# A change to a kernel

A Trainium2 kernel in raw Bass. Each change is traced through the code before it is run; then its result is given, and at the end why.

## The inputs

From the reference program:

~~~python
kernel_name = 'mk_vit_tower_postln_d1_tok_img256_r4_55465c'
~~~

The reference program's inputs, by name, type and shape:

~~~text
x: float32 [4, 1, 1024, 64]
L0_tok_d_gamma_batched: float32 [1024, 1024]
L0_tok_Wq: float32 [64, 64]
L0_tok_bq: float32 [64]
L0_tok_Wk: float32 [64, 64]
L0_tok_bk: float32 [64]
L0_tok_Wv: float32 [64, 64]
L0_tok_bv: float32 [64]
L0_tok_Wo: float32 [64, 64]
L0_tok_bo: float32 [64]
L0_tok_prelu_a: float32 []
L0_attn_W_in: float32 [64, 256]
L0_attn_b_in: float32 [256]
L0_attn_W_conv: float32 [128, 128]
L0_attn_b_conv: float32 [128]
L0_attn_A_log: float32 [128, 16]
L0_attn_W_bc: float32 [128, 32]
L0_attn_b_bc: float32 [32]
L0_attn_W_dt: float32 [128, 128]
L0_attn_b_dt: float32 [128]
L0_attn_W_out: float32 [128, 64]
L0_attn_b_out: float32 [64]
L0_ffn_route_id: int32 [64]
L0_ffn_Wi: float32 [128, 64]
L0_ffn_bi: float32 [128]
L0_ffn_Wr: float32 [2, 16, 128, 128]
L0_ffn_br: float32 [2, 16, 128]
L0_ffn_Ws: float32 [2, 1, 128, 128]
L0_ffn_bs: float32 [2, 1, 128]
L0_ffn_Wo: float32 [64, 128]
L0_ffn_bo: float32 [64]
~~~

## The kernel

This version passes the check below. Parts that the changes do not touch are left out, as marked.

~~~python
from collections import namedtuple
from contextlib import ExitStack
import concourse.bass as bass
from concourse import mybir
F32 = mybir.dt.float32
BF16 = mybir.dt.bfloat16
I32 = mybir.dt.int32
ALU = mybir.AluOpType
ACT = mybir.ActivationFunctionType
AX = mybir.AxisListType
P = 128
IMAGES = 4
T = 1024
D = 64
INNER = 128
STATES = 16
HID = 128
EXPERTS = 16
LAYERS = 2
HALF = T // 2
TILES = T // P
GROUPS = 64
GROUPS_IMG = GROUPS // IMAGES
GROUP = T // GROUPS_IMG
STEPS = STATES
# ... lines 26 to 34 left out
TOTAL = 2 * STATES * IMAGES
# ... lines 36 to 40 left out
FIRST_WORK_USES, WORK_USES = 12, 22
# ... lines 42 to 44 left out
USE_YT, USE_OUT1, USE_VAR1, USE_F0, USE_L1, USE_L2, USE_OUT2, USE_VAR2, USE_ROWS = 0, 2, 3, 4, 6, 8, 10, 11, 12
TAIL_USES = 13
TAIL_SETUP = 3
EARLY, LATE = 0, 1
RESIDUAL, REST, WHOLE = range(3)
TAIL_FILL = {
# ... lines 51 to 54 left out
    (14, LATE): ((USE_OUT2, REST),), (15, LATE): ((USE_VAR2, WHOLE),), (17, EARLY): ((USE_ROWS, WHOLE),),
}
ACT_TAIL = {4: USE_OUT1, 5: USE_VAR1, 6: USE_F0, 7: USE_F0 + 1, 14: USE_OUT2, 15: USE_VAR2, 17: USE_ROWS}
DVE_TAIL = {2: USE_YT, 3: USE_YT + 1, 6: USE_VAR1, 8: USE_L1, 11: USE_L1 + 1, 12: USE_L2, 13: USE_L2 + 1, 16: USE_VAR2}
TAIL_FROM = {
    USE_OUT1: (USE_YT, USE_YT + 1), USE_L1: (USE_F0,), USE_L1 + 1: (USE_F0 + 1,), USE_L2: (USE_L1,),
    USE_L2 + 1: (USE_L1 + 1,), USE_OUT2: (USE_L2, USE_L2 + 1),
}
# ... lines 63 to 71 stand in the diff
BIAS_ROWS = 96
BIAS_STEPS = 6
PACK = [
    ("w_q", D), ("w_k", P), ("wvb", P), ("wo_tok", D), ("w_main_t", 2 * D), ("w_conv", INNER), ("b_main", 1),
    ("b_conv", 1), ("bo_tok", 1), ("prelu_a", 1), ("eps", 1), ("a_log", STATES),
    ("ident", P), ("w_gate", INNER), ("b_gate", 1), ("w_bc", 2 * STATES), ("b_bc", 1),
    ("w_dt", INNER), ("b_dt", 1), ("w_out_t", INNER), ("b_out", 1), ("w_i", HID), ("b_i", 1),
# ... lines 79 to 86 left out
def vit_layer(nc, xT, gammaT, packed, routed_w, route, out):
    with ExitStack() as ctx:
# ... lines 89 to 97 left out
        group_w = sb("group_w", [P, GROUPS_IMG, LAYERS, HID])
# ... lines 99 to 106 left out
        onehot = sb("onehot", [BIAS_ROWS, GROUPS], BF16)
        bias_w = sb("bias_w", [BIAS_ROWS, LAYERS * HID], BF16)
        route_ok = sb("route_ok", [1, 2, GROUPS])
        route_x = sb("route_x", [1, GROUPS], I32)
        w_out_c = sb("w_out_c", [P, D])
        w_o_c = sb("w_o_c", [P, D])
# ... lines 113 to 131 left out
        y_t = sb("y_t", [P, T])
        ln_x = sb("ln_x", [P, HALF])
        ln_q = sb("ln_q", [P, HALF])
        h1T = sb("h1T", [P, HALF])
        ln_y = sb("ln_y", [P, HALF])
        res = sb("res", [P, HALF])
        f = sb("f", [P, T])
        yg = f
# ... lines 140 to 145 left out
        acc_y = ps("acc_y", [P, T])
        slot = ps("decay", [P, T])
        work = ps("work", [P, T])
        acc_r = ps("acc_r", [P, HALF])
        tail = ps("tail", [P, HALF])
        bc_dram = nc.dram_tensor("bc_dram", (IMAGES, 2 * STATES, T), F32, kind="Internal").ap()
        def const(name, rows=P, row0=0):
            at, cols = PACK_AT[name]
            return pack[row0:row0 + rows, at:at + cols]
        ident = const("ident")
# ... lines 156 to 167 left out
        s_rt = sem("route_steps")
# ... lines 169 to 171 left out
        s_gw = [sem(f"group_weights_loaded_{g}") for g in range(2)]
        work_full = sem("work_full")
        work_read = sem("work_read")
        tail_full = sem("tail_full")
        tail_read = sem("tail_read")
# ... lines 177 to 180 left out
        half_y_read = [sem(f"y_of_half_{g}_read") for g in range(2)]
# ... lines 182 to 185 left out
        half_out = [sem(f"normed_of_half_{g}_ready") for g in range(2)]
# ... lines 187 to 196 left out
        s_bias = sem("biases_split")
# ... lines 198 to 209 left out
        scan_done = sem("half_scans_done")
        c_loaded = [sem(f"c_row_loaded_{i}") for i in range(3)]
        hc_ready = sem("halves_of_hc_ready")
        hc_used = sem("halves_of_hc_used")
        y_read = sem("y_read")
        ln_sq = sem("ln_squared")
        ln_log = sem("ln_log_steps")
        ln_out = sem("ln_out")
        rows_ready = sem("rows_ready")
        stored = sem("out_stored")
        PHASES = range(-1, IMAGES + 2)
        def parts(p, n):
            k = STEPS * p + n
            if 0 <= p < IMAGES and p in SPLIT:
                return [(2 * k, 2 * k + 1), (2 * k + 1, 2 * k + 2)]
            return [(2 * k, 2 * k + 2)]
        def last_steps(p, n, i):
# ... lines 227 to 235 stand in the diff
            head = p + 1 if p + 1 < IMAGES else None
            following = p + 2 if p + 2 < IMAGES else None
            return head, following, STEPS * p + n
        def scanned(k):
            return 0 <= k < STEPS * IMAGES
# ... lines 241 to 276 left out
        def gate_at(b):
            if b == 0:
                return slot, slot_full, slot_read, 8
            return work, work_full, work_read, work_use(b, 18)
        def dt_use(b):
            return work_use(b, 10 if b == 0 else 20)
# ... lines 283 to 293 stand in the diff
            _, full, _, before = tail_at(b, use)
            return full, before + 1
        def tail_taken(b, use):
            _, _, read, before = tail_at(b, use)
            return read, before + 1
        block = ctx.enter_context(nc.Block())
        @block.sync
        def _(sp):
            sp.dma_start(x_in[0:D, :], xT[0]).then_inc(s_x, 16)
            sp.dma_start(gam[:, 0, :], gammaT[0:P, :]).then_inc(s_gam[0], 16)
            for j in range(1, TILES):
                sp.dma_start(gam[:, j, :], gammaT[j * P:(j + 1) * P, :]).then_inc(s_gam[j], 16)
            sp.dma_start(expert_w[:, :, 0:EXPERTS, :], routed_w).then_inc(s_rw, 16)
            sp.wait_ge(first_full, 4)
            sp.dma_start(x_in[0:D, :], xT[1]).then_inc(s_x, 16)
            def rows(k, row0):
# ... lines 310 to 312 left out
                first, s = HALF * (n // TILES), 2 * (n % TILES)
# ... lines 314 to 317 left out
            def load_c(k):
                if k >= 3:
                    sp.wait_ge(hc_ready, 2 * (k - 2))
                sp.dma_start(into(c_row, k), rows(k, STATES)).then_inc(c_loaded[k % 3], 16)
            def load_b(k):
                b, n = k // STEPS, k % STEPS
                if n == 0:
                    sp.wait_ge(bc_stored, 64 * (b + 1))
                if k >= 3:
                    for q in begun(2 * (k - 3), 2 * (k - 2)):
                        sp.wait_ge(*ub_made(q))
                sp.dma_start(into(b_row, k), rows(k, 0)).then_inc(b_loaded[k % 3], 16)
# ... lines 330 to 333 left out
            def load_group(b, g):
                if b >= 1:
                    sp.wait_ge(*tail_filled(b - 1, USE_L2 + g // 8))
                sp.dma_start(group_w[:, g, :, :].unsqueeze(2), expert_w[:, :, bass.ds(chosen[g], 1), :])\
                    .then_inc(s_gw[g // 8], 16)
            def load_late_group(g):
# ... lines 340 to 345 stand in the diff
                    if head is not None and n == 11:
                        sp.wait_ge(side_read, side_use(head, SIDE_BC) + 1)
                        for i in range(4):
                            sp.dma_start(bc_dram[head, :, i * 256:(i + 1) * 256], bc[32 * i:32 * i + 32, :])\
# ... lines 350 to 354 left out
                    if n == STEPS - 1 and p + 3 < IMAGES:
                        if head == 0:
                            sp.wait_ge(next_full, 4)
                        else:
                            sp.wait_ge(side_full, side_use(head, SIDE_K1) + 1)
                        sp.dma_start(x_in[0:D, :], xT[p + 3]).then_inc(s_x, 16)
# ... lines 361 to 363 left out
                    if 0 <= p < ALONE and 4 <= n < 12:
                        if p == 0 and n == 4:
                            sp.wait_ge(s_rt, 6)
                            sp.wait_ge(s_cw, 3)
                        for g in (2 * n - 8, 2 * n - 7):
                            look_up_group(p, g)
# ... lines 370 to 383 stand in the diff
                    first = g * HALF + i * HALF // 2
                    sp.dma_start(out[ALONE, first:first + HALF // 2, :].rearrange("(c t) d -> t c d", t=P),
                                 half_res[g].rearrange("p (c i d) -> p i c d", d=D, i=2)[:, i, :, :]).then_inc(stored, 16)
            sp.wait_ge(stored, 32 * ALONE + 64)
        @block.tensor
        def _(pe):
# ... lines 390 to 393 left out
            nc.tensor.matmul(tail[:, 0:D], const("wvb", D), const("wo_tok", D), start=True, stop=True)\
                .then_inc(tail_full, 1)
            def folded_weights():
                pe.wait_ge(tail_read, 1)
                nc.tensor.matmul(tail[:, 192:192 + INNER], const("w_main_t"), const("w_conv"), start=True, stop=True)
                nc.tensor.matmul(tail[:, 320:321], const("w_conv"), const("b_main"), start=True, stop=True)\
                    .then_inc(tail_full, 1)
            def keep_warm(bank, times):
                for _ in range(times):
                    nc.tensor.matmul(bank[:, 0:2 * INNER], gam[:, 0, 0:P], gam[:, 0, 0:2 * INNER], start=True, stop=True)
            def keys(i, bank):
                return nc.tensor.matmul(bank, const("w_k"), x_in[:, i * HALF:(i + 1) * HALF], start=True, stop=True)
            def queries(bank):
                for i in range(2):
                    mm = nc.tensor.matmul(bank[D * i:D * i + D, :], const("w_q"), x_in[:, i * HALF:(i + 1) * HALF],
                                          start=True, stop=True)
                return mm
            def values(bank):
                for c in range(TILES):
                    mm = nc.tensor.matmul(bank[:, c * D:(c + 1) * D], x_in[:, c * P:(c + 1) * P], wvo[:, :],
# ... lines 414 to 434 left out
            def side_projection(b, use):
                pe.wait_ge(side_read, side_use(b, use))
                if use == SIDE_Q:
                    pe.wait_ge(s_x, 16 * (b + 2))
                    mm = queries(acc_r)
                elif use == SIDE_V:
                    mm = values(acc_r)
                else:
                    mm = keys(use == SIDE_K1, acc_r[:, :])
# ... lines 444 to 458 left out
            def retention(b, j):
# ... lines 460 to 465 left out
                for i in range(2):
                    mm = nc.tensor.matmul(acc_r[D * i:D * i + D, :], v_sb[:, j, :],
# ... lines 468 to 486 left out
            def from_xc(b):
                pe.wait_ge(work_read, conv_use(b) + 2)
                for i in range(4):
                    mm = nc.tensor.matmul(acc_r[32 * i:32 * i + 32, 0:256], const("w_bc"),
# ... lines 491 to 497 left out
            def states_out(q):
# ... lines 499 to 503 left out
                if job.state == 0 and job.image:
                    pe.wait_ge(y_read, job.image)
                for c in range(job.halves * TILES // 2):
                    at, to = job.at % 6 * HALF + c * P, job.first + c * P
                    mm = nc.tensor.matmul(acc_y[:, to:to + P], hc[:, at:at + P], ident,
                                          start=(job.state == 0 and c % 4 == 0), stop=(job.state == STATES - 1),
                                          is_transpose=True, skip_group_check=True)
                mm.then_inc(hc_used, job.halves)
            def begin_tail(b, use):
                _, _, read, before = tail_at(b, use)
                pe.wait_ge(read, before)
            def residual(b, use):
                begin_tail(b, use)
                source = hT[:, b % 2, :] if use == USE_OUT1 else h1T[:, :]
                nc.tensor.matmul(tail_at(b, use)[0], const("centre"), source, start=True, stop=False,
# ... lines 519 to 576 stand in the diff
                                     skip_group_check=True)
            def half_layer(g, layer, i, bank, columns):
                if layer == 0:
                    pe.wait_ge(s_lw[g], 16 * 8)
                pe.wait_ge(half_f_ready[g][i], F_IN if layer == 0 else F_L1)
                first = GROUPS_IMG * ALONE + 8 * g + 4 * i
                nc.tensor.matmul(bank[:, columns].rearrange("p (g t) -> p g t", t=GROUP),
# ... lines 584 to 586 left out
                for e in range(4):
                    at = columns.start + e * GROUP
                    mm = nc.tensor.matmul(bank[:, at:at + GROUP], late_w[:, 8 * g + 4 * i + e, layer, :],
                                          half_f[g][:, (4 * i + e) * GROUP:(4 * i + e + 1) * GROUP],
                                          start=False, stop=True, skip_group_check=True)
                mm.then_inc(half_full[g], 1)
            def half_tail(g, part):
                bank_a, bank_b, bank_c = half_banks(g)
# ... lines 595 to 604 stand in the diff
                            at = g * HALF + i * HALF // 2 + c * P
                            mm = nc.tensor.transpose(bank[:, c * P:(c + 1) * P], y_t[:, at:at + P], ident)
                        mm.then_inc(full, 1)
                if part == "out1":
                    for i in range(2):
                        pe.wait_ge(half_f_ready[g][i], F_YG)
                        mm = nc.tensor.matmul(bank_c[D * i:D * i + D, chunk(0)], w_out_c[:, :], half_f[g][:, chunk(i)],
                                              start=False, stop=True, skip_group_check=True)
                    mm.then_inc(full, 1)
                if part == "var1":
                    pe.wait_ge(half_sq[g], 1)
                    nc.tensor.matmul(bank_a[:, chunk(0)], const("average"), half_q[g], start=True, stop=True)\
                        .then_inc(full, 1)
                if part == "f":
                    pe.wait_ge(half_out[g], 1)
                    for i, bank in enumerate((bank_a, bank_b)):
                        nc.tensor.matmul(bank[:, chunk(0)], const("w_i", D, D * i), half_h1[g][D * i:D * i + D, :],
                                         start=True, stop=True).then_inc(full, 1)
                if part == "layer1":
                    half_layer(g, 0, 0, bank_a, chunk(0))
                    half_layer(g, 0, 1, bank_b, chunk(0))
                    nc.tensor.matmul(bank_c[:, chunk(0)], const("centre"), half_h1[g], start=True, stop=False,
                                     skip_group_check=True)
# ... lines 628 to 630 left out
                if part == "out2":
                    for i in range(2):
                        pe.wait_ge(half_f_ready[g][i], F_L2)
                        mm = nc.tensor.matmul(bank_c[D * i:D * i + D, chunk(0)], w_o_c[:, :], half_f[g][:, chunk(i)],
# ... lines 635 to 638 left out
                    nc.tensor.matmul(bank_b[:, chunk(0)], const("average"), half_q[g], start=True, stop=True)\
                        .then_inc(full, 1)
                if part == "rows":
                    pe.wait_ge(half_out[g], 2)
                    for c in range(TILES // 4):
                        mm = nc.tensor.transpose(bank_a[:, c * P:(c + 1) * P], half_y[g][:, c * P:(c + 1) * P], ident)
                    mm.then_inc(full, 1)
            def centred_weights():
                pe.wait_ge(tail_read, 2)
# ... lines 648 to 652 left out
                mm = nc.tensor.matmul(tail[:, 257:258], const("centre"), const("b_o"), start=True, stop=True)
                mm.then_inc(tail_full, 1)
# ... lines 655 to 658 left out
            for p in range(-1, IMAGES):
                for n in range(STEPS):
                    head, following, k = step_of(p, n)
                    for b, m in last_steps(p, n, 0):
                        last_part(b, m, EARLY)
                    if head is not None and n + 1 < TILES:
                        scores(head, n + 1)
# ... lines 666 to 681 stand in the diff
                                half_tail(0, HALF_PE[2 * n + i])
                    if head is not None and n == 9:
                        conv_product(head)
                    if head is not None and n == 10:
# ... lines 686 to 692 left out
                    if p != ALONE:
                        for b, m in last_steps(p, n, 0):
                            last_part(b, m, LATE)
                    if head is not None and n == 9:
                        gate_product(head)
                    if p == -1 and n == 8:
# ... lines 699 to 727 stand in the diff
        def _(act):
            act.dma_start(pack[:, 0:PACK_FIRST], packed[:, 0:PACK_FIRST]).then_inc(s_pack, 16)
            act.dma_start(pack[:, PACK_FIRST:], packed[:, PACK_FIRST:]).then_inc(s_pack2, 16)
            act.preload_act_table_set("natural_log_exp_and_others")
            act.dma_start(route_i[:, :], route.partition_broadcast(BIAS_ROWS)).then_inc(s_route, 16)
            act.wait_ge(s_pack, 16)
            nc.scalar.activation(neg_a[:, :], const("a_log"), ACT.Exp).then_inc(s_ea, 1)
            at = PACK_AT["bo_tok"][0]
            nc.scalar.activation(neg_ba[:, :], pack[:, at:at + 2], ACT.Copy, scale=-1.0).then_inc(s_neg, 1)
# ... lines 737 to 750 left out
            def fill_slot(q):
# ... lines 752 to 757 left out
                for at, halves in ((job.at, 1), (job.at + 1, 1)) if in_halves else ((job.at, job.halves),):
                    if at + halves > 2:
                        act.wait_ge(scan_done, at + halves - 2)
                    first = job.first + (at - job.at) * HALF
# ... lines 762 to 809 left out
            def gates(b):
                pair, full, read, before = gate_at(b)
                if b >= 2:
                    act.wait_ge(*tail_taken(b - 2, USE_YT + 1))
                for i in range(2):
                    at = slice(i * HALF, (i + 1) * HALF)
                    act.wait_ge(full, before + i + 1)
                    nc.scalar.activation(gate[:, b % 2, at], pair[:, at], ACT.Silu, bias=const("b_gate")).then_inc(read, 1)
            def softplus_parts(b):
                if b >= 2:
                    act.wait_ge(decay_ready, 2 * STEPS * (b - 1))
                    act.wait_ge(u_ready, b - 1)
                for i in range(2):
                    act.wait_ge(work_full, dt_use(b) + i + 1)
                    at = slice(i * HALF, (i + 1) * HALF)
                    nc.scalar.activation(delta[:, b % 2, at], work[:, at], ACT.Abs, bias=const("b_dt")).then_inc(sp_step, 1)
                    nc.scalar.activation(work[:, at], work[:, at], ACT.Relu, bias=const("b_dt")).then_inc(sp_step, 1)
            def softplus_curve(b):
                act.wait_ge(sp_step, 6 * b + 4)
# ... lines 829 to 842 stand in the diff
                    if count:
                        act.wait_ge(ln_out, count)
                    bias = b_c[:, 0:1] if use == USE_OUT1 else b_c[:, 1:2]
                    nc.scalar.activation(ln_q[:, :], bank[:, :], ACT.Square, bias=bias).then_inc(ln_sq, 1)
                    nc.scalar.activation(ln_x[:, :], bank[:, :], ACT.Identity, bias=bias)\
                        .then_inc(tail_taken(b, use)[0], 1)
                if use in (USE_VAR1, USE_VAR2):
                    count = 2 * b + (use == USE_VAR2)
                    act.wait_ge(*tail_filled(b, use))
                    nc.scalar.activation(bank[:, :], bank[:, :], ACT.Ln, bias=const("eps")).then_inc(ln_log, 1)
                    act.wait_ge(ln_log, 2 * count + 1)
                    nc.scalar.activation(bank[:, :], bank[:, :], ACT.Exp, scale=-0.5).then_inc(ln_log, 1)
                if use == USE_ROWS:
                    act.wait_ge(*tail_filled(b, use))
                    if b:
                        act.wait_ge(stored, 32 * b)
                    nc.scalar.activation(res[:, :], bank[:, :], ACT.Copy).then_inc(rows_ready, 1)
                    act.wait_ge(rows_ready, b + 1)
                    act.sem_inc(tail_taken(b, use)[0], 1)
                if use in RELUS:
                    i = (use - USE_L1) % 2
                    act.wait_ge(*tail_filled(b, use))
                    nc.scalar.activation(f[:, i * HALF:(i + 1) * HALF], bank[:, :], ACT.Relu)\
                        .then_inc(tail_taken(b, use)[0], 1)
                if use in (USE_F0, USE_F0 + 1):
                    i = use - USE_F0
                    act.wait_ge(*tail_filled(b, use))
                    nc.scalar.activation(f[:, i * HALF:(i + 1) * HALF], bank[:, :], ACT.Relu, bias=const("b_i"))\
                        .then_inc(tail_taken(b, use)[0], 1)
            def half_tail(g, part):
                bank_a, bank_b, bank_c = half_banks(g)
                full = half_full[g]
                if part == "y":
                    act.wait_ge(hc_used, 2 * STEPS * ALONE + STATES * (g + 1))
                    if g == 0:
                        act.wait_ge(*tail_filled(ALONE - 1, USE_YT + 1))
                    for i in range(2):
                        columns = slice(g * HALF + i * HALF // 2, g * HALF + (i + 1) * HALF // 2)
                        nc.scalar.activation(y_t[:, columns], acc_y[:, columns], ACT.Copy).then_inc(half_y_read[g], 1)
                if part in ("square1", "square2"):
                    second = part == "square2"
                    act.wait_ge(full, FULL_OUT2 if second else FULL_OUT1)
                    nc.scalar.activation(half_q[g], bank_c[:, chunk(0)], ACT.Square, bias=b_c[:, second:second + 1])\
                        .then_inc(half_sq[g], 1)
                    if second:
                        act.wait_ge(half_out[g], 1)
                    nc.scalar.activation(half_x[g], bank_c[:, chunk(0)], ACT.Identity, bias=b_c[:, second:second + 1])\
                        .then_inc(half_x_ready[g], 1)
                if part in ("log1", "log2"):
                    second = part == "log2"
                    bank = bank_b if second else bank_a
                    act.wait_ge(full, FULL_VAR2 if second else FULL_VAR1)
                    nc.scalar.activation(bank[:, chunk(0)], bank[:, chunk(0)], ACT.Ln, bias=const("eps"))\
                        .then_inc(half_log[g], 1)
                    act.wait_ge(half_log[g], 3 if second else 1)
                    nc.scalar.activation(bank[:, chunk(0)], bank[:, chunk(0)], ACT.Exp, scale=-0.5)\
                        .then_inc(half_log[g], 1)
                if part == "f":
                    for i, bank in enumerate((bank_a, bank_b)):
                        if g == 0 or i == 0:
                            act.wait_ge(full, FULL_F + i)
                            nc.scalar.activation(half_f[g][:, chunk(i)], bank[:, chunk(0)], ACT.Relu, bias=const("b_i"))\
                                .then_inc(half_f_ready[g][i], 1)
                if part in ("layer1", "layer2"):
                    second = part == "layer2"
                    for i, bank in enumerate((bank_a, bank_b)):
                        if g == 0 or i == 1:
                            act.wait_ge(full, (FULL_L2 if second else FULL_L1) + i)
                            nc.scalar.activation(half_f[g][:, chunk(i)], bank[:, chunk(second)], ACT.Relu)\
                                .then_inc(half_f_ready[g][i], 1)
                if part == "rows":
                    act.wait_ge(full, FULL_ROWS)
                    nc.scalar.activation(half_res[g], bank_a[:, chunk(0)], ACT.Copy).then_inc(half_rows[g], 1)
            first_evictions()
            for p in PHASES:
                for n in range(STEPS):
# ... lines 919 to 921 left out
                    for i, (start, end) in enumerate(parts(p, n)):
# ... lines 923 to 938 left out
                        if i == 0 and following is not None and head > 0 and n in SIDE_AT:
                            side_eviction(head, SIDE_AT[n])
                        for q in ended(start, end):
                            if JOBS[q].halves == 1 and JOBS[q].first == 0:
# ... lines 943 to 958 stand in the diff
                half_tail(1, "layer2")
                half_tail(1, "square2")
                half_tail(1, "log2")
                half_tail(1, "rows")
            end_of_program()
        @block.gpsimd
        def _(pool):
            def combine_weights():
# ... lines 967 to 973 left out
                for layer in range(LAYERS):
                    w = expert_w[:, layer, 0:EXPERTS, :]
                    nc.gpsimd.tensor_tensor(w, w, expert_w[:, layer, EXPERTS, :].unsqueeze(1)
                                            .broadcast_to([P, EXPERTS, HID]), ALU.add).then_inc(s_cw, 1)
# ... lines 978 to 1008 left out
        def _(dve):
# ... lines 1010 to 1116 left out
            def weight_scores(b, j):
# ... lines 1118 to 1124 left out
                if TILES * b + j >= 2:
                    dve.wait_ge(gv_done, TILES * b + j - 1)
# ... lines 1127 to 1134 left out
            def step_sizes(b):
                dve.wait_ge(sp_step, 6 * b + 6)
                for i in range(2):
                    at = slice(i * HALF, (i + 1) * HALF)
                    nc.vector.tensor_tensor(delta[:, b % 2, at], work[:, at], delta[:, b % 2, at], ALU.add)\
                        .then_inc(delta_ready, 1)
                dve.wait_ge(delta_ready, 2 * b + 2)
                dve.sem_inc(work_read, 2)
            def inputs(b):
# ... lines 1144 to 1151 stand in the diff
                    _, _, read, before = gate_at(b)
# ... lines 1153 to 1159 stand in the diff
                        .then_inc(tail_taken(b, use)[0], 1)
                if use in (USE_VAR1, USE_VAR2):
                    count = 2 * b + (use == USE_VAR2)
                    dve.wait_ge(ln_log, 2 * count + 2)
                    if use == USE_VAR1 and b:
                        dve.wait_ge(*tail_filled(b - 1, USE_OUT2))
                    if use == USE_VAR2 and b:
                        dve.wait_ge(*tail_filled(b - 1, USE_ROWS))
                    nc.vector.tensor_tensor(h1T[:, :] if use == USE_VAR1 else ln_y[:, :], ln_x[:, :], bank[:, :],
                                            ALU.mult).then_inc(ln_out, 1)
                    dve.wait_ge(ln_out, count + 1)
                    dve.sem_inc(tail_taken(b, use)[0], 1)
            def half_tail(g, part):
                bank_a, bank_b, bank_c = half_banks(g)
                full = half_full[g]
                if part == "y":
                    for i, bank in enumerate((bank_a, bank_b)):
                        dve.wait_ge(full, FULL_Y + i)
                        at = g * HALF + i * HALF // 2
                        nc.vector.tensor_tensor(half_f[g][:, chunk(i)], gate[:, ALONE % 2, at:at + HALF // 2],
                                                bank[:, chunk(0)], ALU.mult).then_inc(half_f_ready[g][i], 1)
                if part in ("var1", "var2"):
                    second = part == "var2"
                    bank = bank_b if second else bank_a
                    dve.wait_ge(half_log[g], 4 if second else 2)
                    dve.wait_ge(half_x_ready[g], 1 + second)
                    nc.vector.tensor_tensor((half_y if second else half_h1)[g], half_x[g], bank[:, chunk(0)], ALU.mult)\
                        .then_inc(half_out[g], 1)
                if part == "f":
                    dve.wait_ge(full, FULL_F + 1)
                    nc.vector.tensor_scalar(half_f[g][:, chunk(1)], bank_b[:, chunk(0)], const("b_i"), 0.0, ALU.add, ALU.max)\
                        .then_inc(half_f_ready[g][1], 1)
                if part in ("layer1", "layer2"):
                    second = part == "layer2"
                    dve.wait_ge(full, FULL_L2 if second else FULL_L1)
                    nc.vector.tensor_scalar(half_f[g][:, chunk(0)], bank_a[:, chunk(second)], 0.0, None, ALU.max)\
                        .then_inc(half_f_ready[g][0], 1)
            for p in PHASES:
                for n in range(STEPS):
# ... lines 1199 to 1205 left out
                    for i, (start, end) in enumerate(parts(p, n)):
                        for q in ended(start, end):
                            if q:
                                scan_job(q)
# ... lines 1210 to 1215 stand in the diff
                        prelu(head)
                    if head == 0 and n == 11:
                        next_evictions((0, 1, 2))
                    if head is not None and n == 12:
                        step_sizes(head)
                    if head is not None and n == 13:
# ... lines 1222 to 1224 left out
                    if p != ALONE:
                        for b, m in last_steps(p, n, 0):
                            last_part(b, m)
                    if p == -1 and n == 8:
                        routes()
                        centred_weights()
                        split_biases()
# ... lines 1232 to 1237 stand in the diff
                half_tail(1, "layer2")
                half_tail(1, "var2")
            end_of_program()
def kernel(**inputs):
# ... lines 1242 to 1286 left out
    for layer in range(LAYERS):
# ... lines 1288 to 1309 left out
~~~

## The check

Each version is built for the chip and then run in the instruction-level simulator with its race detector on. The run must end, and the outputs must be finite and agree with the reference within bounds. A version can fail by a data race, a semaphore race, a deadlock, NaN or inf, wrong values, a read of memory that it has not written, or a refusal by the build. The simulator fills memory that was never written with NaN and refuses most reads of bytes that still belong to an earlier tile. The race detector takes semaphore waits and drains, with what follows from them, as order. Queue order serves between TensorE's matmuls and transposes, except in the row-tile case below; on another engine it does not order a compute instruction's write after an earlier compute instruction's read, whatever the distance. It also counts as data races, when nothing orders them, two engines on one PSUM bank and 32-partition quadrant, reads included; two matmuls from different row tiles of one tiling mode into one bank and quadrant; and two Pool instructions in which different Q7 cores both read or both write the same 16 partitions, the cores being counted from each operand's start partition. A wait on an engine's compute instruction covers its earlier compute instructions. Most reads of SBUF or PSUM bytes last written under another tensor's name are refused, padding included.

## Change 1, to the kernel above

~~~diff
--- before.py
+++ after.py
@@ -63,9 +63,23 @@
 ALONE = IMAGES - 1
 LAST_STEPS = 19
 RELUS = (USE_L1, USE_L1 + 1, USE_L2, USE_L2 + 1)
-HALF_PE = {20: "y", 21: "out1", 22: "var1", 24: "f", 25: "layer1", 27: "layer2", 28: "out2", 29: "var2", 31: "rows"}
-HALF_ACT = {20: "y", 22: "square1", 23: "log1", 24: "f", 26: "layer1", 28: "layer2", 29: "square2", 30: "log2", 31: "rows"}
-HALF_DVE = {21: "y", 23: "var1", 30: "var2"}
+BESIDE = ALONE - 1
+BESIDE_TAIL = (USE_YT, USE_OUT1, USE_F0, USE_L1, USE_L2, USE_OUT2, USE_VAR2, USE_ROWS)
+BESIDE_WORK = (USE_YT + 1, USE_VAR1, USE_F0 + 1, USE_L1 + 1, USE_L2 + 1)
+BESIDE_PE = {
+    5: (USE_YT, USE_YT + 1), 7: (USE_OUT1,), 9: (USE_VAR1,), 12: (USE_F0, USE_F0 + 1), 14: (USE_L1,), 15: (USE_L1 + 1,),
+    16: (USE_L2,), 17: (USE_L2 + 1,), 19: (USE_OUT2,), 21: (USE_VAR2,), 24: (USE_ROWS,),
+}
+BESIDE_Y = 3
+BESIDE_ACT = {
+    7: (USE_OUT1,), 9: (USE_VAR1,), 12: (USE_F0, USE_F0 + 1), 14: (USE_L1,), 15: (USE_L1 + 1,), 16: (USE_L2,),
+    17: (USE_L2 + 1,), 19: (USE_OUT2,), 21: (USE_VAR2,), 24: (USE_ROWS,),
+}
+BESIDE_DVE = {5: (USE_YT,), 6: (USE_YT + 1,), 11: (USE_VAR1,), 23: (USE_VAR2,)}
+BESIDE_STORE = 13
+HALF_PE = {21: "y", 22: "out1", 24: "var1", 27: "f", 29: "layer1", 31: "layer2"}
+HALF_ACT = {19: "y", 22: "square1", 24: "log1", 27: "f", 29: "layer1", 31: "layer2"}
+HALF_DVE = {21: "y", 26: "var1"}
 FULL_Y, FULL_OUT1, FULL_VAR1, FULL_F, FULL_L1, FULL_L2, FULL_OUT2, FULL_VAR2, FULL_ROWS = 1, 3, 4, 5, 7, 9, 11, 12, 13
 F_YG, F_IN, F_L1, F_L2 = 1, 2, 3, 4
 WARM_FROM, WARM_TO = 2, 20
@@ -227,9 +241,7 @@
             steps = []
             if i == 0 and 0 <= p - 2 < ALONE - 1 and n + STEPS < LAST_STEPS:
                 steps.append((p - 2, n + STEPS))
-            if p == ALONE:
-                steps += [(p - 1, m) for m in range(LAST_STEPS) if 2 + 8 * m // 5 == 2 * n + i]
-            elif i == 0 and 0 <= p - 1 < ALONE:
+            if i == 0 and 0 <= p - 1 < BESIDE:
                 steps.append((p - 1, n))
             return steps
         def step_of(p, n):
@@ -283,11 +295,16 @@
         def side_use(b, use):
             return use if b == 0 else 1 + SIDE_USES * (b - 1) + use
         def tail_at(b, use):
+            if b == BESIDE and use in BESIDE_WORK:
+                return (work[:, 0:HALF], work_full, work_read,
+                        FIRST_WORK_USES + WORK_USES * ALONE + BESIDE_WORK.index(use))
+            if b == BESIDE:
+                return tail[:, :], tail_full, tail_read, TAIL_SETUP + TAIL_USES * b + BESIDE_TAIL.index(use)
             return tail[:, :], tail_full, tail_read, TAIL_SETUP + TAIL_USES * b + use
         def half_banks(g):
             if g == 0:
                 return work[:, 0:HALF], work[:, HALF:T], acc_r[:, :]
-            return slot[:, HALF:T], tail[:, :], work[:, HALF:T]
+            return slot[:, HALF:T], tail[:, :], slot[:, 0:HALF]
         def chunk(i):
             return slice(i * HALF // 2, (i + 1) * HALF // 2)
         def tail_filled(b, use):
@@ -340,6 +357,11 @@
                 sp.wait_ge(work_read, work_use(ALONE, 2 * TILES))
                 sp.dma_start(late_w[:, g, :, :].unsqueeze(2), expert_w[:, :, bass.ds(chosen[g], 1), :])\
                     .then_inc(s_lw[g // 8], 16)
+            def store_rows(b):
+                sp.wait_ge(rows_ready, b + 1)
+                for g in range(2):
+                    sp.dma_start(out[b, g * HALF:(g + 1) * HALF, :].rearrange("(c t) d -> t c d", t=P),
+                                 res[:, :].rearrange("p (c i d) -> p i c d", d=D, i=2)[:, g, :, :]).then_inc(stored, 16)
             for p in PHASES:
                 for n in range(STEPS):
                     head, following, k = step_of(p, n)
@@ -370,14 +392,11 @@
                     if 0 <= p < ALONE and n >= 12:
                         for g in range(4 * n - 48, 4 * n - 44):
                             load_group(p, g)
-                    for i in range(len(parts(p, n))):
-                        for b, m in last_steps(p, n, i):
-                            if m == LAST_STEPS - 1:
-                                sp.wait_ge(rows_ready, b + 1)
-                                for g in range(2):
-                                    sp.dma_start(out[b, g * HALF:(g + 1) * HALF, :].rearrange("(c t) d -> t c d", t=P),
-                                                 res[:, :].rearrange("p (c i d) -> p i c d", d=D, i=2)[:, g, :, :])\
-                                        .then_inc(stored, 16)
+                    for b, m in last_steps(p, n, 0):
+                        if m == LAST_STEPS - 1:
+                            store_rows(b)
+                    if p == ALONE and n == BESIDE_STORE:
+                        store_rows(BESIDE)
             for g in range(2):
                 sp.wait_ge(half_rows[g], 1)
                 for i in range(2):
@@ -519,58 +538,65 @@
                                  skip_group_check=True)
             def last_part(b, n, half_step):
                 for use, part in TAIL_FILL.get((n, half_step), ()):
-                    bank = tail_at(b, use)[0]
                     if part == RESIDUAL:
                         residual(b, use)
-                        continue
-                    if part == WHOLE:
-                        begin_tail(b, use)
-                    if use in (USE_YT, USE_YT + 1):
-                        i = use - USE_YT
-                        pe.wait_ge(y_read, b + 1)
-                        for c in range(4 * i, 4 * i + 4):
-                            mm = nc.tensor.transpose(bank[:, (c % 4) * P:(c % 4 + 1) * P], y_t[:, c * P:(c + 1) * P],
-                                                     ident)
-                    elif use in (USE_OUT1, USE_OUT2):
-                        weights, source = (w_out_c, yg) if use == USE_OUT1 else (w_o_c, f)
-                        for i in range(2):
-                            mm = nc.tensor.matmul(bank[D * i:D * i + D, :], weights[:, :],
-                                                  source[:, i * HALF:(i + 1) * HALF],
-                                                  start=False, stop=True, skip_group_check=True)
-                    elif use in (USE_VAR1, USE_VAR2):
-                        pe.wait_ge(ln_sq, 2 * b + (1 if use == USE_VAR1 else 2))
-                        mm = nc.tensor.matmul(bank[:, :], const("average"), ln_q[:, :], start=True, stop=True)
-                    elif use in (USE_F0, USE_F0 + 1):
-                        i = use - USE_F0
-                        pe.wait_ge(ln_out, 2 * b + 1)
-                        mm = nc.tensor.matmul(bank[:, :], const("w_i", D, D * i), h1T[D * i:D * i + D, :],
-                                              start=True, stop=True)
-                    elif use in (USE_L1, USE_L1 + 1, USE_L2, USE_L2 + 1):
-                        layer, i = (use - USE_L1) // 2, (use - USE_L1) % 2
-                        if b == 0 and use == USE_L1:
-                            pe.wait_ge(s_bias, BIAS_STEPS)
-                            pe.wait_ge(s_rt, 3)
-                        if layer == 0:
-                            pe.wait_ge(s_gw[i], 16 * 8 * (b + 1))
-                        first = GROUPS_IMG * b + 8 * i
-                        nc.tensor.matmul(bank[:, :].rearrange("p (g t) -> p g t", t=GROUP),
-                                         bias_w[:, layer * HID:(layer + 1) * HID],
-                                         onehot[:, first:first + 8].unsqueeze(2).broadcast_to([BIAS_ROWS, 8, GROUP]),
-                                         start=True, stop=False, skip_group_check=True)
-                        for g in range(8 * i, 8 * i + 8):
-                            mm = nc.tensor.matmul(bank[:, (g % 8) * GROUP:(g % 8 + 1) * GROUP], group_w[:, g, layer, :],
-                                                  f[:, g * GROUP:(g + 1) * GROUP], start=False, stop=True,
-                                                  skip_group_check=True)
-                    elif use == USE_ROWS:
-                        pe.wait_ge(ln_out, 2 * b + 2)
-                        for c in range(TILES // 2):
-                            mm = nc.tensor.transpose(bank[:, c * P:(c + 1) * P], ln_y[:, c * P:(c + 1) * P], ident)
-                    mm.then_inc(tail_filled(b, use)[0], 1)
+                    else:
+                        fill_tail(b, use, part)
+            def fill_tail(b, use, part):
+                bank = tail_at(b, use)[0]
+                if part == WHOLE and use in (USE_OUT1, USE_OUT2):
+                    residual(b, use)
+                elif part == WHOLE:
+                    begin_tail(b, use)
+                if b == BESIDE:
+                    for source in TAIL_FROM.get(use, ()):
+                        pe.wait_ge(*tail_taken(b, source))
+                if use in (USE_YT, USE_YT + 1):
+                    i = use - USE_YT
+                    pe.wait_ge(y_read, b + 1)
+                    for c in range(4 * i, 4 * i + 4):
+                        mm = nc.tensor.transpose(bank[:, (c % 4) * P:(c % 4 + 1) * P], y_t[:, c * P:(c + 1) * P],
+                                                 ident)
+                elif use in (USE_OUT1, USE_OUT2):
+                    weights, source = (w_out_c, yg) if use == USE_OUT1 else (w_o_c, f)
+                    for i in range(2):
+                        mm = nc.tensor.matmul(bank[D * i:D * i + D, :], weights[:, :],
+                                              source[:, i * HALF:(i + 1) * HALF],
+                                              start=False, stop=True, skip_group_check=True)
+                elif use in (USE_VAR1, USE_VAR2):
+                    pe.wait_ge(ln_sq, 2 * b + (1 if use == USE_VAR1 else 2))
+                    mm = nc.tensor.matmul(bank[:, :], const("average"), ln_q[:, :], start=True, stop=True)
+                elif use in (USE_F0, USE_F0 + 1):
+                    i = use - USE_F0
+                    pe.wait_ge(ln_out, 2 * b + 1)
+                    mm = nc.tensor.matmul(bank[:, :], const("w_i", D, D * i), h1T[D * i:D * i + D, :],
+                                          start=True, stop=True)
+                elif use in (USE_L1, USE_L1 + 1, USE_L2, USE_L2 + 1):
+                    layer, i = (use - USE_L1) // 2, (use - USE_L1) % 2
+                    if b == 0 and use == USE_L1:
+                        pe.wait_ge(s_bias, BIAS_STEPS)
+                        pe.wait_ge(s_rt, 3)
+                    if layer == 0:
+                        pe.wait_ge(s_gw[i], 16 * 8 * (b + 1))
+                    first = GROUPS_IMG * b + 8 * i
+                    nc.tensor.matmul(bank[:, :].rearrange("p (g t) -> p g t", t=GROUP),
+                                     bias_w[:, layer * HID:(layer + 1) * HID],
+                                     onehot[:, first:first + 8].unsqueeze(2).broadcast_to([BIAS_ROWS, 8, GROUP]),
+                                     start=True, stop=False, skip_group_check=True)
+                    for g in range(8 * i, 8 * i + 8):
+                        mm = nc.tensor.matmul(bank[:, (g % 8) * GROUP:(g % 8 + 1) * GROUP], group_w[:, g, layer, :],
+                                              f[:, g * GROUP:(g + 1) * GROUP], start=False, stop=True,
+                                              skip_group_check=True)
+                elif use == USE_ROWS:
+                    pe.wait_ge(ln_out, 2 * b + 2)
+                    for c in range(TILES // 2):
+                        mm = nc.tensor.transpose(bank[:, c * P:(c + 1) * P], ln_y[:, c * P:(c + 1) * P], ident)
+                mm.then_inc(tail_filled(b, use)[0], 1)
             def half_residual(g, bank):
                 if g == 0:
                     pe.wait_ge(side_read, side_use(ALONE, SIDE_BC) + 1)
                 else:
-                    pe.wait_ge(half_out[0], 2)
+                    pe.wait_ge(scan_done, TOTAL - 1)
                 for i in range(2):
                     nc.tensor.matmul(bank[D * i:D * i + D, chunk(0)], const("centre", D, D * g)[:, D * g:D * g + D],
                                      hT[D * g:D * g + D, ALONE % 2, chunk(i)], start=True, stop=False,
@@ -595,10 +621,10 @@
                 full = half_full[g]
                 if part == "y":
                     if g == 0:
-                        pe.wait_ge(work_read, FIRST_WORK_USES + WORK_USES * ALONE)
+                        pe.wait_ge(*tail_taken(BESIDE, BESIDE_WORK[-1]))
                     else:
                         pe.wait_ge(scan_done, TOTAL)
-                        pe.wait_ge(tail_read, TAIL_SETUP + TAIL_USES * ALONE)
+                        pe.wait_ge(*tail_taken(BESIDE, BESIDE_TAIL[-1]))
                     for i, bank in enumerate((bank_a, bank_b)):
                         pe.wait_ge(half_y_read[g], 1 + i)
                         for c in range(TILES // 4):
@@ -666,16 +692,17 @@
                     if head is not None and n < TILES:
                         retention(head, n)
                     for i, (start, end) in enumerate(parts(p, n)):
-                        if i:
-                            for b, m in last_steps(p, n, i):
-                                last_part(b, m, EARLY)
                         if p == ALONE and WARM_FROM <= 2 * n + i < WARM_TO:
                             keep_warm(work[:, HALF:T], 1)
+                        if p == ALONE and 2 * n + i >= 22:
+                            if 2 * n + i == 22:
+                                pe.wait_ge(half_y_read[0], 2)
+                            keep_warm(acc_y, 1)
                         for q in ended(start - 4, end - 4):
                             states_out(q)
                         if p == ALONE:
-                            for b, m in last_steps(p, n, i):
-                                last_part(b, m, LATE)
+                            for use in BESIDE_PE.get(2 * n + i, ()):
+                                fill_tail(BESIDE, use, WHOLE)
                             if 2 * n + i in HALF_PE:
                                 if HALF_PE[2 * n + i] == "y":
                                     half_residual(0, half_banks(0)[2])
@@ -699,29 +726,29 @@
                         centred_weights()
                         keep_warm(slot, 2)
             def end_of_program():
-                half_residual(1, half_banks(1)[2])
                 for q in ended(TOTAL - 4, TOTAL - 2):
                     states_out(q)
-                pe.wait_ge(scan_done, TOTAL)
-                keep_warm(slot, 1)
+                half_residual(1, half_banks(1)[2])
+                keep_warm(acc_y, 1)
                 for q in ended(TOTAL - 2, TOTAL):
                     states_out(q)
-                keep_warm(slot, 1)
+                half_tail(0, "out2")
                 half_tail(1, "y")
-                keep_warm(slot, 1)
+                half_tail(0, "var2")
                 half_tail(1, "out1")
-                keep_warm(slot, 1)
+                keep_warm(acc_y, 1)
+                half_tail(0, "rows")
                 half_tail(1, "var1")
-                keep_warm(slot, 3)
+                keep_warm(acc_y, 3)
                 half_tail(1, "f")
-                keep_warm(slot, 1)
+                keep_warm(acc_y, 1)
                 half_tail(1, "layer1")
                 half_tail(1, "layer2")
-                keep_warm(slot, 1)
+                keep_warm(acc_y, 1)
                 half_tail(1, "out2")
-                keep_warm(slot, 1)
+                keep_warm(acc_y, 1)
                 half_tail(1, "var2")
-                keep_warm(slot, 3)
+                keep_warm(acc_y, 3)
                 half_tail(1, "rows")
             end_of_program()
         @block.scalar
@@ -829,14 +856,16 @@
                 nc.scalar.activation(delta[:, b % 2, :], delta[:, b % 2, :], ACT.Exp, scale=-1.0).then_inc(sp_step, 1)
                 act.wait_ge(sp_step, 6 * b + 5)
                 nc.scalar.activation(delta[:, b % 2, :], delta[:, b % 2, :], ACT.Ln, bias=1.0).then_inc(sp_step, 1)
+            def y_out(b):
+                act.wait_ge(hc_used, 2 * STEPS * (b + 1))
+                nc.scalar.activation(y_t[:, :], acc_y[:, :], ACT.Copy).then_inc(y_read, 1)
             def last_part(b, n):
                 if n == 1:
-                    act.wait_ge(hc_used, 2 * STEPS * (b + 1))
-                    nc.scalar.activation(y_t[:, :], acc_y[:, :], ACT.Copy).then_inc(y_read, 1)
-                use = ACT_TAIL.get(n)
-                if b == ALONE - 1 and DVE_TAIL.get(n) in RELUS:
-                    use = DVE_TAIL[n]
-                bank = None if use is None else tail_at(b, use)[0]
+                    y_out(b)
+                if n in ACT_TAIL:
+                    take_tail(b, ACT_TAIL[n])
+            def take_tail(b, use):
+                bank = tail_at(b, use)[0]
                 if use in (USE_OUT1, USE_OUT2):
                     count = 2 * b + (use == USE_OUT2)
                     act.wait_ge(*tail_filled(b, use))
@@ -943,16 +972,24 @@
                                 save_carry(q)
                         for b, m in last_steps(p, n, i):
                             last_part(b, m)
-                        if p == ALONE and 2 * n + i in HALF_ACT:
-                            half_tail(0, HALF_ACT[2 * n + i])
                         for q in range(len(JOBS)):
                             if own_limit(start) <= JOBS[q].at < own_limit(end) and on_vector(q):
                                 own_decay(q)
+                        if p == ALONE:
+                            if 2 * n + i == BESIDE_Y:
+                                y_out(BESIDE)
+                            for use in BESIDE_ACT.get(2 * n + i, ()):
+                                take_tail(BESIDE, use)
+                            if 2 * n + i in HALF_ACT:
+                                half_tail(0, HALF_ACT[2 * n + i])
                     if head is not None and n == 8:
                         act.preload_act_table_set("silu_and_others")
             def end_of_program():
                 half_tail(1, "y")
+                half_tail(0, "square2")
+                half_tail(0, "log2")
                 half_tail(1, "square1")
+                half_tail(0, "rows")
                 half_tail(1, "log1")
                 half_tail(1, "f")
                 half_tail(1, "layer1")
@@ -1144,8 +1181,10 @@
                 dve.wait_ge(delta_ready, 2 * b + 2)
                 nc.vector.tensor_tensor(u[:, b % 2, :], delta[:, b % 2, :], xc, ALU.mult).then_inc(u_ready, 1)
             def last_part(b, n):
-                use = DVE_TAIL.get(n)
-                bank = None if use is None else tail_at(b, use)[0]
+                if n in DVE_TAIL:
+                    take_tail(b, DVE_TAIL[n])
+            def take_tail(b, use):
+                bank = tail_at(b, use)[0]
                 if use in (USE_YT, USE_YT + 1):
                     at = slice((use - USE_YT) * HALF, (use - USE_YT + 1) * HALF)
                     dve.wait_ge(*tail_filled(b, use))
@@ -1153,7 +1192,7 @@
                     dve.wait_ge(read, before + 2)
                     nc.vector.tensor_tensor(yg[:, at], gate[:, b % 2, at], bank[:, :], ALU.mult)\
                         .then_inc(tail_taken(b, use)[0], 1)
-                if use in RELUS and b < ALONE - 1:
+                if use in RELUS:
                     i = (use - USE_L1) % 2
                     dve.wait_ge(*tail_filled(b, use))
                     nc.vector.tensor_scalar(f[:, i * HALF:(i + 1) * HALF], bank[:, :], 0.0, None, ALU.max)\
@@ -1210,6 +1249,8 @@
                         if p == ALONE:
                             for b, m in last_steps(p, n, i):
                                 last_part(b, m)
+                            for use in BESIDE_DVE.get(2 * n + i, ()):
+                                take_tail(BESIDE, use)
                             if 2 * n + i in HALF_DVE:
                                 half_tail(0, HALF_DVE[2 * n + i])
                     if head is not None and n == 8:
@@ -1232,6 +1273,7 @@
             def end_of_program():
                 weigh_last()
                 half_tail(1, "y")
+                half_tail(0, "var2")
                 half_tail(1, "var1")
                 half_tail(1, "f")
                 half_tail(1, "layer1")
~~~

### Trace

1. The diff, in order.
 - Tables: `BESIDE = 2`. `BESIDE_TAIL` has 8 uses in `tail` and `BESIDE_WORK` 5 in `work[:, 0:HALF]`. New half-step tables for PE, ACT and DVE; `HALF_*` shortened and moved.
 - `last_steps`: image 2 leaves the generic tail.
 - `tail_at`: counters for image 2. `half_banks(1)`: third bank becomes `slot[:, 0:HALF]`.
 - SP: `store_rows`, image 2 at n == 13.
 - PE: `fill_tail`; `half_residual(1)` waits `scan_done`; waits of half "y" rewritten; warm matmuls go to `acc_y`; new end order.
 - ACT and DVE: `y_out`, `take_tail`, the BESIDE tables, new end order.

2. Are any tail steps lost? `last_steps(3, n, 0)` gives image 1 steps 16, 17, 18 at n = 0, 1, 2. In phase 3 PE still runs EARLY but no longer LATE. The last printed row of `TAIL_FILL` has `(15, LATE)` then `(17, EARLY)`; lines 51 to 54 stand before it. The `USE_ROWS` fill of image 1 is EARLY, so it runs at n = 1. DVE takes VAR2 (step 16), ACT takes ROWS (17), SP stores (18). Phases 4 and 5 give nothing, since p-2 = 2 is not below 2. Image 2 has 13 uses: PE lists all 13, ACT takes 9 plus the two in-place VAR steps, DVE takes YT, YT+1, VAR1, VAR2. None is missing.

3. Counters. Image 1 ends at tail count 3+13+13 = 29. Image 2 has before = 29..36, and ROWS taken is 37. Work: 12+66 = 78 earlier uses, image 2 before = 78..82, L2+1 taken is 83. The old fixed `TAIL_SETUP + TAIL_USES * ALONE` is gone, replaced by `tail_taken(BESIDE, BESIDE_TAIL[-1])` = 37. Eight takers on `tail` are DVE YT, ACT OUT1, F0, L1, L2, OUT2, DVE VAR2, ACT ROWS. Each is followed by a PE wait before the next fill, so increments on each counter are ordered.

4. Image 2, first trips. ACT `y_out(2)` at half step 3 waits `hc_used` 96. PE at half step 3 has `end - 4` = 96, so it emits through half 95. State 0 of image 3 waits `y_read` 3 on PE at half step 4, after ACT's half step 3. PE 5 fills YT (tail_read 29, from ACT at half step 2) and YT+1 (work_read 78). DVE 5 and 6 write `yg`, which is `f`. Does image 1's OUT2 matmul still read `f`? The wait on the YT fill covers that earlier PE instruction. PE 7 writes the residual after tail_read 30, then waits for both YT takes (30 and 79) before reading `yg`.

5. Middle trips. VAR1 in work waits work_read 79 and `ln_sq` 5. ACT leaves `ln_log` at 10; DVE 11 waits 10, writes `h1T` after `tail_filled(1, USE_OUT2)`, then raises work_read to 80. PE 12 waits `ln_out` 5 and fills F0 in `tail` and F1 in `work`. Those come from row tiles 0 and 64, but lie in different banks. L1 waits F0 taken, L1+1 waits F0+1 taken, L2 waits L1, L2+1 waits L1+1. ACT's L1 relu writes `f[:, 0:512]` while PE L1+1 reads groups 8 to 15, columns 512 on. Disjoint.

6. Last trips of image 2. OUT2 at 19 waits L2 and L2+1 taken; ACT waits `ln_out` 5 before `ln_x`. VAR2 at 21 needs `ln_sq` 6; DVE 23 needs `ln_log` 12. ROWS at 24 needs `ln_out` 6; ACT waits `stored` 64, given by the store at n = 2. SP n = 13 is half step 26, after ACT 24. Final stored is 32*3+64 = 160, as waited.

7. Can warm matmuls in `work[:, HALF:T]` meet readers of image 3's head? They begin at half step 2. PE's earlier `states_out` waits on scans near half 94, while `step_sizes(3)` runs at phase 2, n = 12, near half 90, earlier on DVE. The wait covers it, and the ACT gate reads precede the dt fills. The lines of `states_out` that wait are left out; the lag of four halves supports this.

8. Warm matmuls in `acc_y` use columns 0:256, the first bank. From half step 22 PE has waited `half_y_read[0]` 2, so ACT finished there. The second half's sums lie in columns 512 on, the next bank. As the Trainium skill's PSUM page says, a first matmul clears bits over its own 2 KiB bank only, so those sums survive. ACT's later read of half 1 is in that other bank too.

9. Half 0. ACT "y" at 19 waits `hc_used` 112; PE half step 19 has `end - 4` = 112. Its `y_t` write waits YT+1 filled, which follows YT on PE. PE 21 waits work_read 83 before `work`, whose bank 0 is then free. DVE 21 waits PE 21, which waits ACT 19 and scan 113, already behind DVE. Then 22/22, 24/24, DVE 26, PE and ACT 27: the DVE-to-PE gap is one half step, as the earlier 23/24 pair had. Layers at 29 and 31 are both on ACT for g = 0.

10. `half_residual(1)` writes slot bank 0 after `scan_done` 127. `fill_slot` waits `at + halves - 2`, so halves alternate and the last one (127) uses the other bank. Scan 126 is finished and ACT fills nothing more in bank 0. Bank 1 gets "y" only after `scan_done` 128, and `tail` after 37. The old wait `half_out[0]` 2 protected `work[:, HALF:T]`, which half 1 no longer uses. No `keep_warm(slot)` remains after the residual to spoil the open sum.

11. End order, as a cycle search. PE: out2(0), y(1), var2(0), out1(1), rows(0), var1(1). ACT: y(1), square2(0), log2(0), square1(1), rows(0), log1(1). DVE: y(1), var2(0), var1(1). PE y(1) needs ACT y(1), which needs `hc_used` 128, given before out2(0). var2(0) needs square2(0), which needs out2(0). log2(0) needs var2(0). out1(1) needs DVE y(1). rows(0) needs DVE var2(0), which needs log2(0). Every edge points forward.

12. Half buffers (`half_f`, `half_q`, `half_x`) are defined in left-out lines. Half 0's second norm now overlaps half 1's first steps. They are indexed by g with semaphores per g; nothing printed shows a shared range. This remains unproved.

13. Weighing. No printed line yields a fault. The riskiest new access is half 1's residual in slot bank 0, closed by `pe.wait_ge(scan_done, TOTAL - 1)`. The remaining doubt is aliasing among the half buffers and the unseen look-ahead of ACT's fills. The forecast is a pass.

Verdict before the run: it passes the check (chance of passing: 80 in 100).

### Result

The version passed the check. It also gave the right result on a Trainium2 chip.

## Why change 1 passed

A near version failed with a data race:

~~~text
RaceCondition: Single-core race (core 0)
WRITE(f) without proper synchronization with prior op READ(f) which is PE instruction #763, but this WRITE is only synchronized with PE instructions through #750.
Prior Instruction I-2433 :  PE Matmult out=[dt.float32@tail_set+32768:[[512, 64], [1, 512]]] in=[dt.float32@f_set+512:[[1024, 128], [1, 512]], dt.float32@w_out_c_set:[[64, 128], [1, 64]]] start_tensor_calc=False stop_tensor_calc=True tile_size=(128, 64) tile_position=(0, 64)  update:S[tail_full]++1
[cut]
~~~

From that version to this one:

~~~diff
--- before.py
+++ after.py
@@ -549,4 +549,7 @@
                 elif part == WHOLE:
                     begin_tail(b, use)
+                if b == BESIDE:
+                    for source in TAIL_FROM.get(use, ()):
+                        pe.wait_ge(*tail_taken(b, source))
                 if use in (USE_YT, USE_YT + 1):
                     i = use - USE_YT
~~~

The riskiest place is image 2's tail, split over two banks with two counters, `tail_read` and `work_read`. With one bank, `begin_tail` for any use implied that all earlier uses had been taken. Now `residual(b, USE_OUT1)` waits only for `tail_read` 30, the take of `USE_YT`. The take of `USE_YT + 1` is `work_read` 79, which PE would otherwise first await at `USE_VAR1`.

The added loop over `TAIL_FROM.get(use, ())` awaits both takes before the two matmuls that read `yg`, which is `f`. With it, DVE's multiply into `f[:, HALF:T]` finishes before PE reads that half.

The near version lacked exactly that loop. Its message names PE #763, reading `f_set+512` with `w_out_c_set`: the `i == 1` matmul of `USE_OUT1`. The write is ordered with PE only through #750. The part of the message shown does not name the writer. It is likely DVE's `USE_YT + 1` multiply, which waits for PE only through the transposes. On that reading the matmul could take stale bytes.

The rule, that another engine's value is consumed only after a wait that covers its producer, comes from the code and the message. The Trainium skill's overview says the same: engines synchronise only through semaphores. The chip run was correct for this version; the near version was not run there.

The trace in hindsight. Step 4 decided it: "waits for both YT takes (30 and 79) before reading `yg`". Recounted, 29 + 1 = 30 and 78 + 1 = 79. The near version had the wait for 30, through `residual`, and lacked the one for 79. Step 13 names half 1's residual as the riskiest access, while the demonstrated near fault is the one step 4 closes. Steps 7 and 12 rested on left-out lines: the waits in `states_out`, and the definitions of `half_f`, `half_q` and `half_x`. Step 10 relied partly on the left-out end of `fill_slot`. The pass settles the aliasing and look-ahead doubts for the checker, and the chip result was right in the run made.

To carry over. When a chain of uses on one bank and counter is split over two, list for each consumer every producer whose take the single counter used to imply, and find a wait that covers each, on the other counter or on another semaphore.
